# A change to a kernel

A Trainium2 kernel in raw Bass. Each change is traced through the code before it is run; then its result is given, and at the end why.

## The inputs

From the reference program:

~~~python
kernel_name = 'mk_vit_tower_d1_tok_img768_r4_f00210'
~~~

The reference program's inputs, by name, type and shape:

~~~text
x: float32 [16, 3, 64, 64]
L0_tok_W0: float32 [64, 48]
L0_tok_b0: float32 [64]
L0_tok_W1: float32 [64, 192]
L0_tok_b1: float32 [64]
L0_tok_W2: float32 [64, 768]
L0_tok_b2: float32 [64]
L0_tok_Wf: float32 [192, 192]
L0_tok_bf: float32 [192]
L0_tok_idx0: int32 [4096]
L0_tok_idx1: int32 [1024]
L0_tok_idx2: int32 [256]
L0_attn_W_attn: float32 [192, 576]
L0_attn_b_attn: float32 [576]
L0_attn_W_proj: float32 [192, 192]
L0_attn_b_proj: float32 [192]
L0_ffn_weights_in: float32 [21, 192]
L0_ffn_weights_out: float32 [21, 192]
~~~

## The kernel

This version passes the check below. Parts that the changes do not touch are left out, as marked.

~~~python
import concourse.bass as bass
from concourse import mybir
from contextlib import ExitStack
B, CH, IMG = 16, 3, 64
GP, EMB = 16, 64
D = 3 * EMB
S = IMG * IMG // GP
P = 128
TT = S // P
NT = B * TT
H, HS = 12, 16
HALF = D // 2
F0, F1, F2 = CH, 4 * CH, 16 * CH
T1, T2 = S // 4, S // 16
NODES = 21
NP = 32
QD = 4
NQ = NT // QD
NH = NT // 2
KO = 6 * NODES
EPS = 1e-5
PARTS = 3
KQ = 6 * HS
KM = KQ + 2
G = 3
HG = H // G
SU = 9
SCALE = 0.25
class Image:
    def __init__(self, pair, off):
        self.pair, self.off = pair, off
        number = off if isinstance(pair, int) else None
        self.first, self.second, self.late, self.last = number == 0, number == 1, number == B - 2, number == B - 1
    def __add__(self, n):
        return Image(self.pair, self.off + n)
    def __sub__(self, n):
        return Image(self.pair, self.off - n)
    def count(self, per, more=0):
        return self.pair * (2 * per) + (self.off * per + more)
def vit_tower_kernel(nc, x0, x1, x2, ix0, ix1, ix2, w0, w1t, w2t, wft, bcol, bf,
# ... lines 41 to 43 left out
    ALU = mybir.AluOpType
    ACT = mybir.ActivationFunctionType
    AX = mybir.AxisListType
    ctx = ExitStack()
    with ctx:
        def sb(name, shape, dt=fp32):
            return ctx.enter_context(nc.sbuf_tensor(name, shape, dt))
        def sem(name):
            return ctx.enter_context(nc.semaphore(name))
        ID = sb("ID", [P, P])
        CARRY = sb("CARRY", [1, 2])
        IDB = sb("IDB", [P, P], bf16)
        MASKQ = sb("MASKQ", [P, 4, P], bf16)
# ... lines 57 to 59 left out
        WFS = sb("WFS", [EMB, 3, D])
        WA = sb("WA", [HALF, 2, 3 * D])
        WP = sb("WP", [HALF, 2, D])
        WIN = sb("WIN", [HALF, 2, NP])
        SEL = sb("SEL", [KO, PARTS])
        W6 = sb("W6", [KO, D], bf16)
        BC = sb("BC", [EMB, 3])
        BFB = sb("BFB", [P, D])
        BQK = sb("BQK", [HALF, 4])
        BV = sb("BV", [P, D])
        BP = sb("BP", [P, D])
# ... lines 71 to 73 left out
        CB = sb("CB", [P, D])
        C0 = sb("C0", [GP * F0, D])
        HT = sb("HT", [P, NT, D])
        ST = sb("ST", [P, NT, 6])
        MV = sb("MV", [P, NT, 2])
        VE = sb("VE", [P, NT])
        SD = sb("SD", [P, NT])
        RSTD = sb("RSTD", [P, NT])
        NMR = sb("NMR", [P, NT])
        XN = sb("XN", [P, TT, D])
        XNT = sb("XNT", [HALF, 2, S])
        PART = [sb(f"PART{i}", [HALF, 4, S], bf16) for i in range(PARTS)]
        RES = sb("RES", [HALF, 4, S])
        QS = [sb(f"QS{i}", [KM, H, S], bf16) for i in range(2)]
        KS = [sb(f"KS{i}", [KM, H, S], bf16) for i in range(2)]
        VA = [sb(f"VA{i}", [P, TT, H, 32]) for i in range(2)]
        MX = sb("MX", [P, TT, H])
        MP = sb("MP", [P, G, TT, 2, HG], bf16)
        MT = sb("MT", [2 * HG, G, S], bf16)
        OT = sb("OT", [P, 3, S])
        RC = sb("RC", [P, TT, H])
        ON = sb("ON", [P, TT, D])
        ONT = sb("ONT", [HALF, 2, S])
# ... lines 97 to 99 left out
        with ExitStack() as early:
            tok = lambda name, shape, dt=fp32: early.enter_context(nc.sbuf_tensor(name, shape, dt))
# ... lines 102 to 104 left out
            G0R = tok("G0R", [P, TT, B, GP * F0])
            G1R = tok("G1R", [P, B, HALF])
            G1T = tok("G1T", [HALF, 2, B, T1])
            G2T = tok("G2T", [F2, GP, B, T2])
            E1 = tok("E1", [EMB, B * T1])
            E2 = tok("E2", [EMB, B * T2])
            Z2 = tok("Z2", [P, 2, D])
            LH = tok("LH", [P, NT, P])
            RH = tok("RH", [P, B, D])
        WEX, WR = H2[0:KO, 0, :], H2[0:KO, 1, :]
        WPART = ON[0:KO, :, :].rearrange("p t d -> p (t d)").bitcast(bf16)[:, 0:PARTS * D].rearrange("p (n d) -> p n d", n=PARTS)
        PT = sb("PT", [P, SU, 512])
        X2 = sb("X2", [P, 2 * QD, D])
        X2T = [sb(f"X2T{i}", [HALF, 2, QD * P]) for i in range(2)]
        LGT = sb("LGT", [P, P])
        LG = sb("LG", [P, NT, NP])
        GE = sb("GE", [P, NT, NODES])
        SG = sb("SG", [P, NT, NODES])
        NS = sb("NS", [P, NT, NODES])
        RE = sb("RE", [P, NT, 22])
        QQ = sb("QQ", [P, NT, 10])
        QE = sb("QE", [P, NT, 12])
        CO = sb("CO", [P, NT, NODES])
        CR = sb("CR", [P, NT, NODES])
        C6 = sb("C6", [P, NT, KO], bf16)
        COT = [sb(f"COT{i}", [KO, QD * P], bf16) for i in range(2)]
        OUTS = sb("OUTS", [P, 4, 2 * D])
        BANK = [ctx.enter_context(nc.psum_tensor(f"bank{i}", [P, 512], fp32)) for i in range(8)]
        ld_idx, ld_const, ld_interp, ld_z2 = sem("ld_idx"), sem("ld_const"), sem("ld_interp"), sem("ld_z2")
        g2_in, g1_in = sem("g2_in"), sem("g1_in")
        g1r_ok, g0r_ok = sem("g1r_ok"), sem("g0r_ok")
        g0_in = [sem(f"g0_in{t}") for t in range(TT)]
        pe_a, pe_d = sem("pe_a"), sem("pe_d")
        act_a, dve_d = sem("act_a"), sem("dve_d")
        va_init = sem("va_init")
        stat, var_ok, sd_ok, rstd_ok, nmr_ok = sem("stat"), sem("var_ok"), sem("sd_ok"), sem("rstd_ok"), sem("nmr_ok")
        xn_ok, xt_ps, xnt_ok, qk_ps, p0_ok, r_ok, p1_ok, p2_ok = [
            sem(n) for n in ("xn_ok", "xt_ps", "xnt_ok", "qk_ps", "p0_ok", "r_ok", "p1_ok", "p2_ok")]
        stored, stacked = [sem(f"stored_{w}") for w in "qk"], sem("stacked")
        v_ps, v_ok = sem("v_ps"), sem("v_ok")
        s_ps, max_ok, mh_ok, mp_ok, mt_ps, mt_ok = [
            sem(n) for n in ("s_ps", "max_ok", "mh_ok", "mp_ok", "mt_ps", "mt_ok")]
        st_ps, exp_ok, av_ps, ot_ok, m_in, cut_ok, carried = [sem(n) for n in ("st_ps", "exp_ok", "av_ps", "ot_ok", "m_in", "cut_ok", "carried")]
        t1_ps, rc_ok, on_ok, t2_ps, ont_ok, pj_ps, h2_ok = [
            sem(n) for n in ("t1_ps", "rc_ok", "on_ok", "t2_ps", "ont_ok", "pj_ps", "h2_ok")]
        w6_ok, x2p_ok, lgt_ok, lt_ps, ch_ok, cr_ok, cm_ok, c6_ok = [
            sem(n) for n in ("w6_ok", "x2p_ok", "lgt_ok", "lt_ps", "ch_ok", "cr_ok", "cm_ok", "c6_ok")]
        st2_ok, mv2_ok, mvh_ok = sem("st2_ok"), sem("mv2_ok"), sem("mvh_ok")
        x2_ok, x2t_ps, x2t_ok, lg_ps, lg_ok, ge_ok, tree = [
            sem(n) for n in ("x2_ok", "x2t_ps", "x2t_ok", "lg_ps", "lg_ok", "ge_ok", "tree")]
        co_ok, cot_ps, cot_ok, o_ps, o_ok = [
            sem(n) for n in ("co_ok", "cot_ps", "cot_ok", "o_ps", "o_ok")]
        out_ok = [sem(f"out_ok{n}") for n in range(2)]
        N_CONST = 17
        S_BANK = [0, 1]
        T_BANK = [2, 3]
        O_BANK = [4, 5]
        MA, MB = 6, 7
        OUT_BANK = [2, 3, 6, 7]
        T1_BANK = [MA, O_BANK[1]]
        block = ctx.enter_context(nc.Block())
        @block.sync
        def _(sp):
            for t, src in ((I2, ix2), (I1, ix1), (I0, ix0)):
                sp.dma_start(t[:, :], src).then_inc(ld_idx, 16)
            sp.dma_start(ID[:, :], identf).then_inc(ld_const, 16)
            sp.dma_start(W2S[:, :, :], w2t.rearrange("(g f) e -> f g e", g=GP)).then_inc(ld_const, 16)
            sp.dma_start(W1S[:, :, :], w1t.rearrange("(g f) e -> f g e", g=2)).then_inc(ld_const, 16)
            sp.dma_start(WFS[:, :, :], wft.rearrange("(l e) o -> e l o", l=3)).then_inc(ld_const, 16)
# ... lines 174 to 191 left out
            def step(b, par, has_front, has_own=True):
                def fixed(value):
                    return value if isinstance(value, int) else sp.snap(value)
                f = b + 1
                image, half, whole = fixed(f.count(1)), fixed(f.count(2, 1)), fixed(f.count(2, 2))
                in_dram = fixed(f.count(16 * PARTS, 16 * PARTS))
                in_rows = [fixed(b.count(G, g + 1)) for g in range(G)] if has_own else None
                view = parts[bass.ds(image, 1), :, :, :, :].rearrange("a n (w m) p s -> (a n) w (m p s)", w=2) if has_front else None
                def store(w, n):
                    if has_front:
                        sp.wait_ge((p0_ok, p1_ok, p2_ok)[n], half if w == 0 else whole)
                        sp.dma_start(parts[bass.ds(image, 1), n, 2 * w:2 * w + 2, :, :].rearrange("a m p s -> p (a m) s"),
                                     PART[n][:, 2 * w:2 * w + 2, :]).then_inc(stored[w], 16)
                def load(w, dst):
                    if has_front:
                        sp.wait_ge(stored[w], in_dram)
                        row = 0
                        for n in (3, 2, 1):
                            src = view[0:n, w, :] if w else view[3 - n:4 - n, w, :].broadcast_to([n, H * HS * S])
                            sp.dma_start(dst[row:row + n * HS, :, :].rearrange("r h s -> r (h s)"),
                                         src.rearrange("n (d c) -> n d c", d=HS)).then_inc(stacked, 16)
                            row += n * HS
                def maxima(g):
                    if has_own:
                        sp.wait_ge(mt_ok, in_rows[g])
                        sp.dma_start(QS[par][KQ:KM, HG * g:HG * (g + 1), :],
                                     MT[:, g, :]).then_inc(m_in, 16)
                store(0, 0)
                store(0, 1)
                maxima(0)
                store(0, 2)
                store(1, 0)
                store(1, 1)
                load(0, QS[1 - par])
                store(1, 2)
                maxima(1)
                load(1, KS[1 - par])
                maxima(2)
            step(Image(0, -1), 1, True, False)
            step(Image(0, 0), 0, True)
            step(Image(0, 1), 1, True)
            with sp.Fori(1, B // 2 - 1) as i:
                step(Image(i, 0), 0, True)
                step(Image(i, 1), 1, True)
            step(Image(0, B - 2), 0, True)
            step(Image(0, B - 1), 1, False)
            for k in range(NT // 4):
                sp.wait_ge(o_ok, 2 * k + 2)
                sp.dma_start(out[4 * k * P:(4 * k + 4) * P, :].rearrange("(t p) d -> p t d", p=P),
                             OUTS[:, 2 * (k % 2):2 * (k % 2) + 2, :].rearrange("p a (t d) -> p (a t) d", d=D)).then_inc(out_ok[k % 2], 16)
            for n in range(2):
                sp.wait_ge(out_ok[n], 16 * (NT // 8))
        @block.gpsimd
        def _(pool):
            pool.wait_ge(ld_idx, 48)
            for j in range(2):
                pool.indirect_dma_start(G2[:, j, :], None, x2, bass.IndirectOffsetOnAxis(ap=I2[:, j:j + 1], axis=0)).then_inc(g2_in, 16)
            for j in range(GP // 2):
                pool.indirect_dma_start(G1[:, j, :], None, x1, bass.IndirectOffsetOnAxis(ap=I1[:, j:j + 1], axis=0)).then_inc(g1_in, 16)
            for t in range(TT):
                for g in range(GP):
# ... lines 253 to 264 left out
            def low(b, w):
                pool.wait_ge(p1_ok, b.count(2, w + 1))
                pool.tensor_tensor(PART[2][:, 2 * w:2 * w + 2, :], RES[:, 2 * w:2 * w + 2, :], PART[1][:, 2 * w:2 * w + 2, :],
                                   ALU.subtract).then_inc(p2_ok, 1)
            def causal(b, g, own):
# ... lines 270 to 272 left out
                pool.wait_ge(exp_ok, b.count(SU, 3 * g + 2 + own))
                pool.tensor_tensor(CARRY[:, 1:2], CARRY[:, 0:1], CARRY[:, 0:1], ALU.add).then_inc(carried, 1)
                for r in ([0, 1], [2])[own]:
                    n = 2 if r < 2 else 4
# ... lines 277 to 279 left out
            def step(b, has_front, has_back):
                if has_back:
                    causal(b - 1, 2, 0)
                if has_front:
                    low(b + 1, 0)
                if has_back:
                    causal(b - 1, 2, 1)
                if has_front:
                    low(b + 1, 1)
                for g in range(2):
                    causal(b, g, 0)
                    causal(b, g, 1)
# ... lines 292 to 302 left out
            for k in range(NQ):
                pool.wait_ge(nmr_ok, 2 if k < NQ - 1 else 3)
                if k >= 2:
                    pool.wait_ge(x2t_ps, k - 1)
# ... lines 307 to 310 left out
        def _(act):
            act.wait_ge(ld_const, 16 * N_CONST)
            job = 0
            def a_bank():
                return BANK[job % 4]
            for b in range(B):
                act.wait_ge(pe_a, job + 1)
                nc.scalar.copy(G2T[:, :, b, :], a_bank()[0:F2, 0:2 * P].rearrange("f (g t) -> f g t", t=T2)).then_inc(act_a, 1)
                job += 1
            act.wait_ge(pe_a, job + 1)
            nc.scalar.activation(E2[:, :], a_bank()[0:EMB, 0:B * T2], ACT.Identity, bias=BC[:, 2:3]).then_inc(act_a, 1)
            job += 1
            act.wait_ge(pe_a, job + 1)
            nc.scalar.copy(Z2[:, :, :], a_bank()[:, 0:2 * D].rearrange("p (a d) -> p a d", a=2)).then_inc(act_a, 1)
            job += 1
            for c in range(2):
# ... lines 327 to 329 left out
            act.wait_ge(dve_d, 6)
            nc.scalar.copy(RH[0:GP * F0, :, :], C0[:, :].rearrange("p (a d) -> p a d", a=1).broadcast_to([GP * F0, B, D])).then_inc(act_a, 1)
            act_extra = 1
            for t in range(TT):
# ... lines 334 to 340 left out
            def front(b):
                act.wait_ge(xt_ps, b.count(1, 1))
                nc.scalar.copy(XNT[:, :, :], BANK[MB][0:HALF, :].rearrange("p (k s) -> p k s", k=2)).then_inc(xnt_ok, 1)
            def first_part(b, w):
                act.wait_ge(qk_ps, b.count(2, w + 1))
                if not b.first:
                    act.wait_ge(stored[w], b.count(16 * PARTS))
                for m in range(2):
                    ins = nc.scalar.activation(PART[0][:, 2 * w + m, :], BANK[MB][0:HALF, m * S:(m + 1) * S],
                                               ACT.Identity, bias=BQK[:, 2 * w + m:2 * w + m + 1])
                ins.then_inc(p0_ok, 1)
            def middle(b, w):
                act.wait_ge(r_ok, b.count(2, w + 1))
                nc.scalar.copy(PART[1][:, 2 * w:2 * w + 2, :], RES[:, 2 * w:2 * w + 2, :]).then_inc(p1_ok, 1)
            def outputs_t(b):
                act.wait_ge(t2_ps, b.count(1, 1))
                nc.scalar.copy(ONT[:, :, :], BANK[MA][0:HALF, :].rearrange("p (k s) -> p k s", k=2)).then_inc(ont_ok, 1)
            def out_group(b, late):
                if not b.first and not late:
                    act.wait_ge(t1_ps, b.count(2))
                if late:
                    act.wait_ge(av_ps, b.count(3, 3))
                    nc.scalar.copy(OT[:, 2, :], BANK[O_BANK[1]][:, 0:S]).then_inc(ot_ok, 1)
                else:
                    act.wait_ge(av_ps, b.count(3, 2))
                    nc.scalar.copy(OT[:, 0:2, :], BANK[O_BANK[0]][:, :].rearrange("p (g s) -> p g s", g=2)).then_inc(ot_ok, 1)
            def exp(b, par, v):
                act.wait_ge(st_ps, b.count(SU, v + 1))
                if not b.first and v % 3 == 0:
                    act.wait_ge(av_ps, (b - 1).count(3, v // 3 + 1))
                nc.scalar.activation(PT[:, v, :], BANK[T_BANK[(SU * par + v) % 2]][:, :], ACT.Exp, scale=SCALE).then_inc(exp_ok, 1)
            def maxima(b, g):
                act.wait_ge(mt_ps, b.count(G, g + 1))
                bank = MA if g == 0 else MB
                nc.scalar.copy(MT[:, g, :], BANK[bank][0:2 * HG, 0:S // 2].bitcast(bf16)).then_inc(mt_ok, 1)
            def step(b, par, has_ahead, has_front, has_back, has_old):
                if has_front:
                    first_part(b + 1, 0)
                if has_back:
                    exp(b - 1, 1 - par, 6)
                    exp(b - 1, 1 - par, 7)
                    out_group(b - 1, False)
                if has_front:
                    middle(b + 1, 0)
                if has_back:
                    exp(b - 1, 1 - par, 8)
                maxima(b, 0)
                if has_front:
                    first_part(b + 1, 1)
                if has_front:
                    middle(b + 1, 1)
                if has_back:
                    out_group(b - 1, True)
                exp(b, par, 0)
                exp(b, par, 1)
                maxima(b, 1)
                exp(b, par, 2)
                if has_back:
                    outputs_t(b - 1)
                exp(b, par, 3)
                exp(b, par, 4)
                if has_ahead:
                    front(b + 2)
                exp(b, par, 5)
                maxima(b, 2)
            front(Image(0, 0))
# ... lines 407 to 409 left out
            front(Image(0, 1))
            step(Image(0, 0), 0, True, True, False, False)
            step(Image(0, 1), 1, True, True, True, False)
            with act.Fori(1, B // 2 - 1) as i:
                step(Image(i, 0), 0, True, True, True, True)
                step(Image(i, 1), 1, True, True, True, True)
            step(Image(0, B - 2), 0, False, True, True, True)
            step(Image(0, B - 1), 1, False, False, True, True)
            last = Image(0, B - 1)
            exp(last, 1, 6)
            exp(last, 1, 7)
            out_group(last, False)
            exp(last, 1, 8)
            act.wait_ge(var_ok, 2)
            lim = NT - QD
            nc.scalar.activation(SD[:, 0:lim], VE[:, 0:lim], ACT.Sqrt).then_inc(sd_ok, 1)
            out_group(last, True)
            def tokens_t(k):
                act.wait_ge(x2t_ps, k + 1)
                if k >= 2:
                    act.wait_ge(lg_ps, k - 1)
                for c in range(2):
                    nc.scalar.copy(X2T[k % 2][:, c, :], BANK[2 * (k % 2) + c][0:HALF, :]).then_inc(x2t_ok, 1)
            def logits_t(k):
                act.wait_ge(lg_ps, k + 1)
                if k >= 1:
                    act.wait_ge(lt_ps, k)
                nc.scalar.copy(LGT[:, :], BANK[MB][:, 0:P]).then_inc(lgt_ok, 1)
            def gelu(u):
                act.wait_ge(lg_ok, u + 1)
                rows = slice(u * NH, (u + 1) * NH)
                nc.scalar.activation(GE[:, rows, :], LG[:, rows, 0:NODES], ACT.Gelu).then_inc(ge_ok, 1)
            def coefficient_parts(u):
                rows = slice(u * NH, (u + 1) * NH)
                act.wait_ge(co_ok, u + 1)
                nc.scalar.copy(C6[:, rows, 0:3 * NODES].rearrange("p t (a n) -> p t a n", a=3),
                               CO[:, rows, :].rearrange("p t (a n) -> p t a n", a=1).broadcast_to([P, NH, 3, NODES])).then_inc(ch_ok, 1)
                act.wait_ge(cr_ok, u + 1)
                nc.scalar.copy(C6[:, rows, 3 * NODES:5 * NODES].rearrange("p t (a n) -> p t a n", a=2),
                               CR[:, rows, :].rearrange("p t (a n) -> p t a n", a=1).broadcast_to([P, NH, 2, NODES])).then_inc(cm_ok, 1)
            def coefficients_t(k):
                act.wait_ge(cot_ps, k + 1)
                if k >= 2:
                    act.wait_ge(o_ps, 2 * (k - 1))
                nc.scalar.copy(COT[k % 2][:, :], BANK[k % 2][0:KO, 0:QD * P // 2].bitcast(bf16)).then_inc(cot_ok, 1)
            tokens_t(0)
            tokens_t(1)
            logits_t(0)
            outputs_t(last)
            for k in range(2, NQ - 1):
                tokens_t(k)
                logits_t(k - 1)
            logits_t(NQ - 2)
            act.wait_ge(var_ok, 3)
            nc.scalar.activation(SD[:, lim:NT], VE[:, lim:NT], ACT.Sqrt).then_inc(sd_ok, 1)
            gelu(0)
            tokens_t(NQ - 1)
            logits_t(NQ - 1)
            coefficient_parts(0)
            coefficients_t(0)
            coefficients_t(1)
            gelu(1)
            coefficients_t(2)
            coefficients_t(3)
            coefficient_parts(1)
            for k in range(NQ // 2, NQ):
                coefficients_t(k)
        @block.vector
        def _(dve):
            dve.wait_ge(ld_const, 16 * N_CONST)
            job = 0
            def d_bank():
                return BANK[4 + job % 4]
            dve.wait_ge(g1_in, 16 * (GP // 2))
            nc.vector.tensor_copy(G1R[:, :, :].rearrange("p b (g f) -> p g b f", f=F1), G1[:, :, :].rearrange("p g (b f) -> p g b f", f=F1)).then_inc(g1r_ok, 1)
            for q in range(4):
                dve.wait_ge(pe_d, job + 1)
                nc.vector.tensor_copy(G1T[:, :, 4 * q:4 * q + 4, :],
                                      d_bank()[0:HALF, :].rearrange("p (b g t) -> p g b t", b=4, g=2)).then_inc(dve_d, 1)
                job += 1
            dve.wait_ge(pe_d, job + 1)
            nc.vector.tensor_tensor(CB[:, :], d_bank()[:, 0:D], BFB[:, :], ALU.add).then_inc(dve_d, 1)
            job += 1
            dve.wait_ge(pe_d, job + 1)
# ... lines 494 to 496 left out
            for q in range(B // 2):
                dve.wait_ge(pe_d, job + 1)
                nc.vector.tensor_tensor(RH[T1:P, 2 * q:2 * q + 2, :], d_bank()[T1:P, 0:2 * D].rearrange("p (b d) -> p b d", b=2),
                                        CB[T1:P, :].rearrange("p (a d) -> p a d", a=1).broadcast_to([T1, 2, D]), ALU.add).then_inc(dve_d, 1)
                job += 1
            done = 0
            for t in range(TT):
# ... lines 504 to 506 left out
                for q in range(B // 2):
# ... lines 508 to 512 left out
                    for b in (2 * q, 2 * q + 1):
                        nc.vector.bn_stats(ST[:, TT * b + t, :], HT[:, TT * b + t, :]).then_inc(stat, 1)
                        done += 1
            dve.wait_ge(stat, NT)
            for k in range(NT):
                nc.vector.bn_aggr(MV[:, k, :], ST[:, k, :]).then_inc(stat, 1)
            def variances(lo, hi):
                nc.vector.tensor_scalar(VE[:, lo:hi], MV[:, lo:hi, 1], EPS, None, ALU.add).then_inc(var_ok, 1)
            def rstd(round_, lo, hi):
                dve.wait_ge(sd_ok, round_)
                nc.vector.reciprocal(RSTD[:, lo:hi], SD[:, lo:hi]).then_inc(rstd_ok, 1)
                dve.wait_ge(rstd_ok, round_)
                nc.vector.scalar_tensor_tensor(NMR[:, lo:hi], MV[:, lo:hi, 0], -1.0, RSTD[:, lo:hi], ALU.mult, ALU.mult).then_inc(nmr_ok, 1)
# ... lines 526 to 563 left out
            def normalise(b, t):
                dve.wait_ge(t1_ps, b.count(2, t + 1))
                o = BANK[T1_BANK[t]][:, 0:3 * P].rearrange("p (h c) -> p h c", h=H)
                nc.vector.reciprocal(RC[:, t, :], o[:, :, HS]).then_inc(rc_ok, 1)
                dve.wait_ge(rc_ok, b.count(2, t + 1))
                nc.vector.tensor_tensor(ON[:, t, :].rearrange("p (h c) -> p h c", h=H), o[:, :, 0:HS],
                                        RC[:, t, :].rearrange("p (h a) -> p h a", a=1).broadcast_to([P, H, HS]), ALU.mult).then_inc(on_ok, 1)
            def minus_max(b, g):
# ... lines 572 to 577 left out
                nc.vector.scalar_tensor_tensor(MP[:, g, :, 1, :], mx, -1.0, MP[:, g, :, 0, :], ALU.mult, ALU.subtract).then_inc(mp_ok, 1)
            def residual(b):
                dve.wait_ge(pj_ps, b.count(1, 1))
                hv = HT[:, bass.ds(b.count(TT), TT), :]
                nc.vector.tensor_tensor(H2[:, :, :], BANK[MA][:, 0:2 * D].rearrange("p (t d) -> p t d", t=2), hv, ALU.add).then_inc(h2_ok, 1)
            def residual_bias(b):
                hv = HT[:, bass.ds(b.count(TT), TT), :]
                dve.wait_ge(h2_ok, b.count(2, 1))
                nc.vector.tensor_tensor(H2[:, :, :], H2[:, :, :], BP[:, :].rearrange("p (a d) -> p a d", a=1).broadcast_to([P, 2, D]),
                                        ALU.add).then_inc(h2_ok, 1)
                dve.wait_ge(h2_ok, b.count(2, 2))
                for t in range(TT):
                    nc.vector.bn_stats(ST2[:, t, :], H2[:, t, :]).then_inc(st2_ok, 1)
                dve.wait_ge(st2_ok, b.count(2, 2))
                nc.vector.tensor_scalar(hv, H2[:, :, :], 1.0, None, ALU.mult)
                for t in range(TT):
                    nc.vector.bn_aggr(MV2[:, t, :], ST2[:, t, :]).then_inc(mv2_ok, 1)
                dve.wait_ge(mv2_ok, b.count(2, 2))
                nc.vector.tensor_scalar(MV[:, bass.ds(b.count(TT), TT), :], MV2[:, :, :], 1.0, None, ALU.mult).then_inc(mvh_ok, 1)
            def step(b, par, has_ahead, has_front, has_back, has_old):
                row_max(b, par, 0)
                row_max(b, par, 1)
                if has_front:
                    rest(b + 1, 0)
                row_max(b, par, 2)
                minus_max(b, 0)
                row_max(b, par, 3)
                if has_front:
                    rest(b + 1, 1)
                row_max(b, par, 4)
                if has_old:
                    residual(b - 2)
                row_max(b, par, 5)
                minus_max(b, 1)
                if has_back:
                    normalise(b - 1, 0)
                    normalise(b - 1, 1)
                row_max(b, par, 6)
                if has_ahead:
                    norm(b + 2)
                row_max(b, par, 7)
                if has_front:
                    values(b + 1, 1 - par)
                row_max(b, par, 8)
                minus_max(b, 2)
                if has_old:
                    residual_bias(b - 2)
            dve.wait_ge(nmr_ok, 1)
            norm(Image(0, 0))
# ... lines 627 to 639 left out
            for n in range(1, PARTS):
                dve.wait_ge(w6_ok, 4 + n)
                nc.vector.scalar_tensor_tensor(W6[:, :], WPART[:, n, :], SEL[:, n:n + 1], W6[:, :], ALU.mult, ALU.add).then_inc(w6_ok, 1)
            step(Image(0, 0), 0, True, True, False, False)
            step(Image(0, 1), 1, True, True, True, False)
            with dve.Fori(1, B // 2 - 1) as i:
                step(Image(i, 0), 0, True, True, True, True)
                step(Image(i, 1), 1, True, True, True, True)
            step(Image(0, B - 2), 0, False, True, True, True)
            step(Image(0, B - 1), 1, False, False, True, True)
            dve.wait_ge(mvh_ok, B - 2)
            lim = NT - QD
            variances(0, lim)
            residual(Image(0, B - 2))
            residual_bias(Image(0, B - 2))
            rstd(2, 0, lim)
            def norm2(k):
                dve.wait_ge(nmr_ok, 2 if k < NQ - 1 else 3)
                if k >= 2:
                    dve.wait_ge(x2t_ps, k - 1)
                for j in range(QD * k, QD * k + 2):
                    ins = nc.vector.tensor_scalar(X2[:, j % (2 * QD), :], HT[:, j, :], RSTD[:, j:j + 1], NMR[:, j:j + 1], ALU.mult, ALU.add)
                ins.then_inc(x2_ok, 1)
            links = [0]
            def link(ins):
                links[0] += 1
                ins.then_inc(tree, 1)
                dve.wait_ge(tree, links[0])
            def walk(u):
                rows = slice(u * NH, (u + 1) * NH)
                dve.wait_ge(lt_ps, (u + 1) * NQ // 2)
                nc.vector.tensor_copy(LG[:, rows, :], BANK[O_BANK[u]][:, :].rearrange("p (t n) -> p t n", t=NH)).then_inc(lg_ok, 1)
                dve.wait_ge(lg_ok, u + 1)
                nc.vector.tensor_scalar(SG[:, rows, :], LG[:, rows, 0:NODES], 0.0, None, ALU.is_gt).then_inc(tree, 1)
                nc.vector.tensor_scalar(NS[:, rows, :], LG[:, rows, 0:NODES], 0.0, None, ALU.is_le).then_inc(tree, 1)
                links[0] += 2
                link(nc.vector.memset(RE[:, rows, 0:1], 1.0))
                for lo, hi in ((0, 1), (1, 3), (3, 7), (7, 10)):
                    kids = RE[:, rows, 2 * lo + 1:2 * hi + 1].rearrange("p t (n c) -> p t n c", c=2)
                    nc.vector.tensor_tensor(kids[:, :, :, 0], RE[:, rows, lo:hi], NS[:, rows, lo:hi], ALU.mult).then_inc(tree, 1)
                    links[0] += 1
                    link(nc.vector.tensor_tensor(kids[:, :, :, 1], RE[:, rows, lo:hi], SG[:, rows, lo:hi], ALU.mult))
                link(nc.vector.reduce_sum(RE[:, rows, 21:22].rearrange("p t a -> p (t a)"), RE[:, rows, 15:20], AX.X))
                link(nc.vector.tensor_scalar(RE[:, rows, 20:21], RE[:, rows, 21:22], -1.0, 6.0, ALU.mult, ALU.add))
            def coefficients(u):
                rows = slice(u * NH, (u + 1) * NH)
                dve.wait_ge(ge_ok, u + 1)
                nc.vector.tensor_tensor(QE[:, rows, 0:11], RE[:, rows, 10:21], GE[:, rows, 10:21], ALU.mult).then_inc(tree, 1)
                nc.vector.memset(CO[:, rows, 0:1], 0.0).then_inc(tree, 1)
                links[0] += 2
                link(nc.vector.tensor_tensor(QQ[:, rows, :], RE[:, rows, 0:10], GE[:, rows, 0:10], ALU.mult))
                nc.vector.tensor_tensor(QE[:, rows, 11:12], QQ[:, rows, 9:10], SG[:, rows, 9:10], ALU.mult).then_inc(tree, 1)
                kids = CO[:, rows, 1:21].rearrange("p t (n c) -> p t n c", c=2)
                nc.vector.tensor_tensor(kids[:, :, :, 0], QQ[:, rows, :], NS[:, rows, 0:10], ALU.mult).then_inc(tree, 1)
                links[0] += 2
                link(nc.vector.tensor_tensor(kids[:, :, 0:9, 1], QQ[:, rows, 0:9], SG[:, rows, 0:9], ALU.mult))
                nc.vector.reduce_sum(CO[:, rows, 20:21].rearrange("p t a -> p (t a)"), QE[:, rows, :], AX.X).then_inc(co_ok, 1)
                dve.wait_ge(ch_ok, u + 1)
                nc.vector.tensor_tensor(CR[:, rows, :], CO[:, rows, :], C6[:, rows, 0:NODES], ALU.subtract).then_inc(cr_ok, 1)
                dve.wait_ge(cm_ok, u + 1)
                nc.vector.tensor_tensor(C6[:, rows, 5 * NODES:], CR[:, rows, :], C6[:, rows, 3 * NODES:4 * NODES], ALU.subtract).then_inc(c6_ok, 1)
            def output(k):
                for j in range(2 * k, 2 * k + 2):
                    dve.wait_ge(o_ps, j + 1)
                    if j >= 4:
                        dve.wait_ge(out_ok[j // 2 % 2], 16 * (j // 4))
                    nc.vector.tensor_tensor(OUTS[:, j % 4, :], BANK[OUT_BANK[j % 4]][:, 0:2 * D], HT[:, 2 * j:2 * j + 2, :].rearrange("p t d -> p (t d)"),
                                            ALU.add).then_inc(o_ok, 1)
            norm2(0)
            normalise(Image(0, B - 1), 0)
            normalise(Image(0, B - 1), 1)
            norm2(1)
            norm2(2)
            residual(Image(0, B - 1))
            residual_bias(Image(0, B - 1))
            dve.wait_ge(mvh_ok, B)
            variances(lim, NT)
            for k in range(3, 6):
                norm2(k)
            walk(0)
            norm2(NQ - 2)
            rstd(3, lim, NT)
            norm2(NQ - 1)
            coefficients(0)
            walk(1)
            coefficients(1)
            for k in range(NQ):
                output(k)
        @block.tensor
        def _(pe):
            pe.wait_ge(ld_const, 16 * N_CONST)
            ja, jd = 0, 0
            def a_bank():
                if ja >= 4:
                    pe.wait_ge(act_a, ja - 3 + (1 if ja >= 20 + 4 else 0))
                return BANK[ja % 4]
            def d_bank():
                if jd >= 4:
                    pe.wait_ge(dve_d, jd - 3)
                return BANK[4 + jd % 4]
            pe.wait_ge(g2_in, 32)
            for b in range(B):
# ... lines 742 to 840 left out
            def scores(b, par, u):
# ... lines 842 to 849 left out
                if r == 0:
                    for j in range(HG):
                        h = HG * g + j
                        nc.tensor.matmul(bank[:, j * P:(j + 1) * P], QS[par][0:KQ, h, 0:P], KS[par][0:KQ, h, 0:P], start=j == 0, stop=False)
                    nc.tensor.matmul(bank[:, :], IDB[:, :], MASKQ[:, :, :].rearrange("p a k -> p (a k)"), start=False, stop=True).then_inc(s_ps, 1)
                else:
                    for j in range(2):
                        h = HG * g + 2 * (r - 1) + j
                        nc.tensor.matmul(bank[:, j * S:(j + 1) * S], QS[par][0:KQ, h, P:S], KS[par][0:KQ, h, :], start=j == 0, stop=False)
                    nc.tensor.matmul(bank[:, :].rearrange("p (h k) -> p h k", h=2)[:, :, P:S], IDB[:, :], MASKQ[:, 0:2, :],
                                     start=False, stop=True).then_inc(s_ps, 1)
            def max_t(b, g, has_ahead=False):
                pe.wait_ge(mp_ok, b.count(G, g + 1))
                bank = MA if g == 0 else MB
# ... lines 864 to 872 left out
                if g > 0 and b.last:
                    pe.wait_ge(mt_ok, b.count(G, 0 if g == 1 else 2))
                for t in range(TT):
                    ins = nc.tensor.transpose(BANK[bank][0:2 * HG, t * P // 2:(t + 1) * P // 2].bitcast(bf16),
                                              MP[:, g, t, :, :].rearrange("p a h -> p (a h)"), IDB[:, :])
                ins.then_inc(mt_ps, 1)
            def scores_t(b, par, v):
                if b.first:
                    if v >= 2:
                        pe.wait_ge(exp_ok, v - 1)
                else:
                    pe.wait_ge(exp_ok, b.count(SU, v - 1))
                bank = BANK[T_BANK[(SU * par + v) % 2]]
                g, r = v // 3, v % 3
                if r == 0:
                    pe.wait_ge(m_in, b.count(G * 16, 16 * (g + 1)))
                if r < 2:
                    for j in range(2):
                        h = HG * g + 2 * r + j
                        ins = nc.tensor.matmul(bank[:, j * S:(j + 1) * S], KS[par][:, h, 0:P], QS[par][:, h, :], start=j == 0, stop=j == 1)
                else:
                    for j in range(HG):
                        h = HG * g + j
                        ins = nc.tensor.matmul(bank[:, j * P:(j + 1) * P], KS[par][:, h, P:S], QS[par][:, h, P:S], start=j == 0, stop=j == HG - 1)
                ins.then_inc(st_ps, 1)
            def weighted(b, par, g):
                pe.wait_ge(cut_ok, b.count(SU, 3 * g + 3))
                if g == 0 and not b.first:
                    pe.wait_ge(ot_ok, (b - 1).count(2, 1))
                if g == 2 and not b.first:
                    pe.wait_ge(on_ok, b.count(2))
                if g == 0:
                    pe.wait_ge(v_ok, b.count(1, 1))
                bank = BANK[O_BANK[g // 2]]
                c = (g % 2) * S
                for j in range(4):
                    nc.tensor.matmul(bank[32 * j:32 * j + 32, c:c + S], VA[par][:, 0, 4 * g + j, :],
                                     PT[:, 3 * g + j // 2, (j % 2) * S:(j % 2 + 1) * S], start=True, stop=False, skip_group_check=True)
                for j in range(4):
                    ins = nc.tensor.matmul(bank[32 * j:32 * j + 32, c + P:c + S], VA[par][:, 1, 4 * g + j, :],
                                           PT[:, 3 * g + 2, j * P:(j + 1) * P], start=False, stop=True, skip_group_check=True)
                ins.then_inc(av_ps, 1)
            def out_t(b, t):
                pe.wait_ge(ot_ok, b.count(2, 2))
                if t == 1:
                    pass
                elif b.first:
                    pe.wait_ge(mt_ok, b.count(G, G + 1))
                else:
                    pe.wait_ge(h2_ok, (b - 1).count(2, 1))
                for g in range(3):
                    ins = nc.tensor.transpose(BANK[T1_BANK[t]][:, g * P:(g + 1) * P], OT[:, g, t * P:(t + 1) * P], ID[:, :])
                ins.then_inc(t1_ps, 1)
            def on_t(b):
                pe.wait_ge(on_ok, b.count(2, 2))
                for k in range(2):
                    for t in range(TT):
                        ins = nc.tensor.transpose(BANK[MA][0:HALF, k * S + t * P:k * S + (t + 1) * P], ON[:, t, k * HALF:(k + 1) * HALF], ID[:, :])
                ins.then_inc(t2_ps, 1)
            def project(b):
                pe.wait_ge(ont_ok, b.count(1, 1))
                if not b.last and not b.late:
                    pe.wait_ge(mt_ok, b.count(G, 2 * G + 1))
                for t in range(TT):
                    for k in range(2):
                        ins = nc.tensor.matmul(BANK[MA][:, t * D:(t + 1) * D], ONT[:, k, t * P:(t + 1) * P], WP[:, k, :], start=k == 0, stop=k == 1)
                ins.then_inc(pj_ps, 1)
            def step(b, par, has_ahead, has_front, has_back, has_old):
                if has_front:
                    qk(b + 1, 0)
                pe.wait_ge(stacked, b.count(6 * 16, 6 * 16))
                scores(b, par, 0)
                scores(b, par, 1)
                if has_back:
                    scores_t(b - 1, 1 - par, 6)
                    scores_t(b - 1, 1 - par, 7)
                    weighted(b - 1, 1 - par, 1)
                scores(b, par, 2)
                if has_back:
                    scores_t(b - 1, 1 - par, 8)
                if has_front:
                    qk(b + 1, 1)
                max_t(b, 0)
                scores(b, par, 3)
                scores(b, par, 4)
                if has_old:
                    project(b - 2)
                if has_back:
                    weighted(b - 1, 1 - par, 2)
                scores(b, par, 5)
                scores_t(b, par, 0)
                scores_t(b, par, 1)
                scores(b, par, 6)
                if has_back:
                    out_t(b - 1, 0)
                    out_t(b - 1, 1)
                scores_t(b, par, 2)
                max_t(b, 1)
                scores(b, par, 7)
                if has_front:
                    v_proj(b + 1)
                if has_back:
                    on_t(b - 1)
                scores(b, par, 8)
                scores_t(b, par, 3)
                scores_t(b, par, 4)
                if has_ahead:
                    xn_t(b + 2)
                scores_t(b, par, 5)
                max_t(b, 2, has_ahead)
                weighted(b, par, 0)
            xn_t(Image(0, 0))
            qk(Image(0, 0), 0)
            qk(Image(0, 0), 1)
            v_proj(Image(0, 0))
            xn_t(Image(0, 1))
            step(Image(0, 0), 0, True, True, False, False)
            step(Image(0, 1), 1, True, True, True, False)
            with pe.Fori(1, B // 2 - 1) as i:
                step(Image(i, 0), 0, True, True, True, True)
                step(Image(i, 1), 1, True, True, True, True)
            step(Image(0, B - 2), 0, False, True, True, True)
            step(Image(0, B - 1), 1, False, False, True, True)
            last = Image(0, B - 1)
            scores_t(last, 1, 6)
            scores_t(last, 1, 7)
            weighted(last, 1, 1)
            scores_t(last, 1, 8)
            project(Image(0, B - 2))
            weighted(last, 1, 2)
            def tokens_t(k):
                pe.wait_ge(x2_ok, k + 1)
                pe.wait_ge(x2p_ok, k + 1)
                if k == 0:
                    pe.wait_ge(max_ok, SU * B)
                elif k == 1:
                    pe.wait_ge(exp_ok, SU * B)
                else:
                    pe.wait_ge(x2t_ok, 2 * (k - 1))
                for c in range(2):
                    for j in range(QD):
                        ins = nc.tensor.transpose(BANK[2 * (k % 2) + c][0:HALF, j * P:(j + 1) * P],
                                                  X2[:, (QD * k + j) % (2 * QD), c * HALF:(c + 1) * HALF], ID[:, :])
                ins.then_inc(x2t_ps, 1)
            def logits(k):
                pe.wait_ge(x2t_ok, 2 * (k + 1))
                if k == 0:
                    pe.wait_ge(mt_ok, G * B)
                else:
                    pe.wait_ge(lgt_ok, k)
                for c in range(2):
                    for j in range(QD):
                        ins = nc.tensor.matmul(BANK[MB][NP * j:NP * (j + 1), 0:P], WIN[:, c, :], X2T[k % 2][:, c, j * P:(j + 1) * P],
                                               start=c == 0, stop=c == 1, skip_group_check=True)
                ins.then_inc(lg_ps, 1)
            def logits_back(k):
                pe.wait_ge(lgt_ok, k + 1)
                u = k // (NQ // 2)
                if k % (NQ // 2) == 0:
                    if u == 0:
                        pe.wait_ge(ot_ok, 2 * B - 1)
                    else:
                        pe.wait_ge(on_ok, 2 * B)
                c = k % (NQ // 2) * P
                nc.tensor.transpose(BANK[O_BANK[u]][:, c:c + P], LGT[:, :], ID[:, :]).then_inc(lt_ps, 1)
            tokens_t(0)
            out_t(last, 0)
            out_t(last, 1)
            tokens_t(1)
            logits(0)
            on_t(last)
            tokens_t(2)
            project(last)
            logits_back(0)
            logits(1)
            for k in range(3, NQ - 1):
                tokens_t(k)
                logits_back(k - 2)
                logits(k - 1)
            logits_back(NQ - 3)
            logits(NQ - 2)
            tokens_t(NQ - 1)
            logits_back(NQ - 2)
            logits(NQ - 1)
            logits_back(NQ - 1)
            def coefficients_t(k):
                pe.wait_ge(c6_ok, k // (NQ // 2) + 1)
                if k == 0:
                    pe.wait_ge(x2t_ok, 2 * NQ)
                elif k >= 2:
                    pe.wait_ge(cot_ok, k - 1)
                for j in range(QD):
                    ins = nc.tensor.transpose(BANK[k % 2][0:KO, j * P // 2:(j + 1) * P // 2].bitcast(bf16), C6[:, QD * k + j, :], IDB[:, :])
                ins.then_inc(cot_ps, 1)
            def output(k):
                pe.wait_ge(cot_ok, k + 1)
                for i in range(2):
                    j = 2 * k + i
                    if j == 2:
                        pe.wait_ge(h2_ok, 2 * B)
                    elif j == 3:
                        pe.wait_ge(lgt_ok, NQ)
                    elif j >= 4:
                        pe.wait_ge(o_ok, j - 3)
                    for t in range(2):
                        ins = nc.tensor.matmul(BANK[OUT_BANK[j % 4]][:, t * D:(t + 1) * D],
                                               COT[k % 2][:, (2 * i + t) * P:(2 * i + t + 1) * P], W6[:, :], start=True, stop=True)
                    ins.then_inc(o_ps, 1)
            pe.wait_ge(w6_ok, 4 + PARTS)
            for k in range(NQ):
                coefficients_t(k)
                if k:
# ... lines 1085 to 1096 left out
def kernel(x, L0_tok_W0, L0_tok_b0, L0_tok_W1, L0_tok_b1, L0_tok_W2, L0_tok_b2, L0_tok_Wf, L0_tok_bf,
# ... lines 1098 to 1103 left out
    def patches(p):
        h = IMG // p
        t = x.reshape(B, CH, h, p, h, p).transpose(2, 4, 0, 3, 5, 1)
        return t.reshape(h * h, B * p * p * CH)
    def by_width(a):
        return a.reshape(a.shape[:-1] + (2, H, HS)).swapaxes(-1, -2).reshape(a.shape)
# ... lines 1110 to 1136 left out
    args = [nc.dram_tensor(n, a.shape, mybir.dt.from_np(a.dtype), kind="ExternalInput").ap() for n, a in arrays.items()]
    out = nc.dram_tensor("out", (B * S, D), mybir.dt.float32, kind="ExternalOutput").ap()
    parts = nc.dram_tensor("parts", (B, PARTS, 4, HALF, S), mybir.dt.bfloat16, kind="Internal").ap()
# ... lines 1140 to 1143 left out
~~~

## The check

Each version is built for the chip and then run in the instruction-level simulator with its race detector on. The run must end, and the outputs must be finite and agree with the reference within bounds. A version can fail by a data race, a semaphore race, a deadlock, NaN or inf, wrong values, a read of memory that it has not written, or a refusal by the build. The simulator fills memory that was never written with NaN and refuses most reads of bytes that still belong to an earlier tile. The race detector takes semaphore waits and drains, with what follows from them, as order. Queue order serves between TensorE's matmuls and transposes, except in the row-tile case below; on another engine it does not order a compute instruction's write after an earlier compute instruction's read, whatever the distance. It also counts as data races, when nothing orders them, two engines on one PSUM bank and 32-partition quadrant, reads included; two matmuls from different row tiles of one tiling mode into one bank and quadrant; and two Pool instructions in which different Q7 cores both read or both write the same 16 partitions, the cores being counted from each operand's start partition. A wait on an engine's compute instruction covers its earlier compute instructions. Most reads of SBUF or PSUM bytes last written under another tensor's name are refused, padding included.

## Change 1, to the kernel above

~~~diff
--- before.py
+++ after.py
@@ -128,7 +128,6 @@
         CR = sb("CR", [P, NT, NODES])
         C6 = sb("C6", [P, NT, KO], bf16)
         COT = [sb(f"COT{i}", [KO, QD * P], bf16) for i in range(2)]
-        OUTS = sb("OUTS", [P, 4, 2 * D])
         BANK = [ctx.enter_context(nc.psum_tensor(f"bank{i}", [P, 512], fp32)) for i in range(8)]
         ld_idx, ld_const, ld_interp, ld_z2 = sem("ld_idx"), sem("ld_const"), sem("ld_interp"), sem("ld_z2")
         g2_in, g1_in = sem("g2_in"), sem("g1_in")
@@ -154,13 +153,15 @@
             sem(n) for n in ("x2_ok", "x2t_ps", "x2t_ok", "lg_ps", "lg_ok", "ge_ok", "tree")]
         co_ok, cot_ps, cot_ok, o_ps, o_ok = [
             sem(n) for n in ("co_ok", "cot_ps", "cot_ok", "o_ps", "o_ok")]
-        out_ok = [sem(f"out_ok{n}") for n in range(2)]
+        out_ok = sem("out_ok")
         N_CONST = 17
         S_BANK = [0, 1]
         T_BANK = [2, 3]
         O_BANK = [4, 5]
         MA, MB = 6, 7
         OUT_BANK = [2, 3, 6, 7]
+        def pair(k):
+            return 2 * ((k + 1) % 2) if k else 0
         T1_BANK = [MA, O_BANK[1]]
         block = ctx.enter_context(nc.Block())
         @block.sync
@@ -235,12 +236,11 @@
                 step(Image(i, 1), 1, True)
             step(Image(0, B - 2), 0, True)
             step(Image(0, B - 1), 1, False)
-            for k in range(NT // 4):
+            for k in range(NQ):
                 sp.wait_ge(o_ok, 2 * k + 2)
-                sp.dma_start(out[4 * k * P:(4 * k + 4) * P, :].rearrange("(t p) d -> p t d", p=P),
-                             OUTS[:, 2 * (k % 2):2 * (k % 2) + 2, :].rearrange("p a (t d) -> p (a t) d", d=D)).then_inc(out_ok[k % 2], 16)
-            for n in range(2):
-                sp.wait_ge(out_ok[n], 16 * (NT // 8))
+                sp.dma_start(out[QD * k * P:QD * (k + 1) * P, :].rearrange("(t p) d -> p t d", p=P),
+                             HT[:, QD * k:QD * (k + 1), :]).then_inc(out_ok, 16)
+            sp.wait_ge(out_ok, 16 * NQ)
         @block.gpsimd
         def _(pool):
             pool.wait_ge(ld_idx, 48)
@@ -416,20 +416,15 @@
             step(Image(0, B - 2), 0, False, True, True, True)
             step(Image(0, B - 1), 1, False, False, True, True)
             last = Image(0, B - 1)
-            exp(last, 1, 6)
-            exp(last, 1, 7)
-            out_group(last, False)
-            exp(last, 1, 8)
+            lim = NT - QD
             act.wait_ge(var_ok, 2)
-            lim = NT - QD
             nc.scalar.activation(SD[:, 0:lim], VE[:, 0:lim], ACT.Sqrt).then_inc(sd_ok, 1)
-            out_group(last, True)
             def tokens_t(k):
                 act.wait_ge(x2t_ps, k + 1)
                 if k >= 2:
                     act.wait_ge(lg_ps, k - 1)
                 for c in range(2):
-                    nc.scalar.copy(X2T[k % 2][:, c, :], BANK[2 * (k % 2) + c][0:HALF, :]).then_inc(x2t_ok, 1)
+                    nc.scalar.copy(X2T[k % 2][:, c, :], BANK[pair(k) + c][0:HALF, :]).then_inc(x2t_ok, 1)
             def logits_t(k):
                 act.wait_ge(lg_ps, k + 1)
                 if k >= 1:
@@ -452,25 +447,32 @@
                 if k >= 2:
                     act.wait_ge(o_ps, 2 * (k - 1))
                 nc.scalar.copy(COT[k % 2][:, :], BANK[k % 2][0:KO, 0:QD * P // 2].bitcast(bf16)).then_inc(cot_ok, 1)
+            exp(last, 1, 6)
+            exp(last, 1, 7)
+            out_group(last, False)
+            exp(last, 1, 8)
             tokens_t(0)
+            out_group(last, True)
+            logits_t(0)
             tokens_t(1)
-            logits_t(0)
+            logits_t(1)
+            tokens_t(2)
             outputs_t(last)
-            for k in range(2, NQ - 1):
+            logits_t(2)
+            for k in range(3, NQ - 2):
                 tokens_t(k)
-                logits_t(k - 1)
-            logits_t(NQ - 2)
+                logits_t(k)
             act.wait_ge(var_ok, 3)
             nc.scalar.activation(SD[:, lim:NT], VE[:, lim:NT], ACT.Sqrt).then_inc(sd_ok, 1)
+            tokens_t(NQ - 2)
+            logits_t(NQ - 2)
             gelu(0)
             tokens_t(NQ - 1)
             logits_t(NQ - 1)
             coefficient_parts(0)
-            coefficients_t(0)
-            coefficients_t(1)
             gelu(1)
-            coefficients_t(2)
-            coefficients_t(3)
+            for k in range(NQ // 2):
+                coefficients_t(k)
             coefficient_parts(1)
             for k in range(NQ // 2, NQ):
                 coefficients_t(k)
@@ -650,8 +652,6 @@
             dve.wait_ge(mvh_ok, B - 2)
             lim = NT - QD
             variances(0, lim)
-            residual(Image(0, B - 2))
-            residual_bias(Image(0, B - 2))
             rstd(2, 0, lim)
             def norm2(k):
                 dve.wait_ge(nmr_ok, 2 if k < NQ - 1 else 3)
@@ -665,10 +665,12 @@
                 links[0] += 1
                 ins.then_inc(tree, 1)
                 dve.wait_ge(tree, links[0])
-            def walk(u):
+            def copy_logits(u):
                 rows = slice(u * NH, (u + 1) * NH)
                 dve.wait_ge(lt_ps, (u + 1) * NQ // 2)
                 nc.vector.tensor_copy(LG[:, rows, :], BANK[O_BANK[u]][:, :].rearrange("p (t n) -> p t n", t=NH)).then_inc(lg_ok, 1)
+            def walk(u):
+                rows = slice(u * NH, (u + 1) * NH)
                 dve.wait_ge(lg_ok, u + 1)
                 nc.vector.tensor_scalar(SG[:, rows, :], LG[:, rows, 0:NODES], 0.0, None, ALU.is_gt).then_inc(tree, 1)
                 nc.vector.tensor_scalar(NS[:, rows, :], LG[:, rows, 0:NODES], 0.0, None, ALU.is_le).then_inc(tree, 1)
@@ -701,26 +703,29 @@
             def output(k):
                 for j in range(2 * k, 2 * k + 2):
                     dve.wait_ge(o_ps, j + 1)
-                    if j >= 4:
-                        dve.wait_ge(out_ok[j // 2 % 2], 16 * (j // 4))
-                    nc.vector.tensor_tensor(OUTS[:, j % 4, :], BANK[OUT_BANK[j % 4]][:, 0:2 * D], HT[:, 2 * j:2 * j + 2, :].rearrange("p t d -> p (t d)"),
-                                            ALU.add).then_inc(o_ok, 1)
+                    h = HT[:, 2 * j:2 * j + 2, :].rearrange("p t d -> p (t d)")
+                    nc.vector.tensor_tensor(h, BANK[OUT_BANK[j % 4]][:, 0:2 * D], h, ALU.add).then_inc(o_ok, 1)
             norm2(0)
+            norm2(1)
+            residual(Image(0, B - 2))
+            residual_bias(Image(0, B - 2))
             normalise(Image(0, B - 1), 0)
             normalise(Image(0, B - 1), 1)
-            norm2(1)
             norm2(2)
+            norm2(3)
             residual(Image(0, B - 1))
             residual_bias(Image(0, B - 1))
             dve.wait_ge(mvh_ok, B)
             variances(lim, NT)
-            for k in range(3, 6):
-                norm2(k)
+            norm2(4)
+            norm2(5)
+            copy_logits(0)
+            rstd(3, lim, NT)
+            norm2(6)
+            norm2(7)
             walk(0)
-            norm2(NQ - 2)
-            rstd(3, lim, NT)
-            norm2(NQ - 1)
             coefficients(0)
+            copy_logits(1)
             walk(1)
             coefficients(1)
             for k in range(NQ):
@@ -994,24 +999,18 @@
             step(Image(0, B - 2), 0, False, True, True, True)
             step(Image(0, B - 1), 1, False, False, True, True)
             last = Image(0, B - 1)
-            scores_t(last, 1, 6)
-            scores_t(last, 1, 7)
-            weighted(last, 1, 1)
-            scores_t(last, 1, 8)
-            project(Image(0, B - 2))
-            weighted(last, 1, 2)
             def tokens_t(k):
                 pe.wait_ge(x2_ok, k + 1)
                 pe.wait_ge(x2p_ok, k + 1)
                 if k == 0:
                     pe.wait_ge(max_ok, SU * B)
-                elif k == 1:
+                elif k == 2:
                     pe.wait_ge(exp_ok, SU * B)
                 else:
-                    pe.wait_ge(x2t_ok, 2 * (k - 1))
+                    pe.wait_ge(x2t_ok, 2 * max(k - 1, 1))
                 for c in range(2):
                     for j in range(QD):
-                        ins = nc.tensor.transpose(BANK[2 * (k % 2) + c][0:HALF, j * P:(j + 1) * P],
+                        ins = nc.tensor.transpose(BANK[pair(k) + c][0:HALF, j * P:(j + 1) * P],
                                                   X2[:, (QD * k + j) % (2 * QD), c * HALF:(c + 1) * HALF], ID[:, :])
                 ins.then_inc(x2t_ps, 1)
             def logits(k):
@@ -1035,23 +1034,29 @@
                         pe.wait_ge(on_ok, 2 * B)
                 c = k % (NQ // 2) * P
                 nc.tensor.transpose(BANK[O_BANK[u]][:, c:c + P], LGT[:, :], ID[:, :]).then_inc(lt_ps, 1)
+            scores_t(last, 1, 6)
+            scores_t(last, 1, 7)
+            weighted(last, 1, 1)
+            scores_t(last, 1, 8)
             tokens_t(0)
+            project(Image(0, B - 2))
+            weighted(last, 1, 2)
+            logits(0)
+            tokens_t(1)
             out_t(last, 0)
             out_t(last, 1)
-            tokens_t(1)
-            logits(0)
+            logits(1)
+            logits_back(0)
+            tokens_t(2)
             on_t(last)
-            tokens_t(2)
+            logits(2)
+            tokens_t(3)
             project(last)
-            logits_back(0)
-            logits(1)
             for k in range(3, NQ - 1):
-                tokens_t(k)
                 logits_back(k - 2)
-                logits(k - 1)
+                logits(k)
+                tokens_t(k + 1)
             logits_back(NQ - 3)
-            logits(NQ - 2)
-            tokens_t(NQ - 1)
             logits_back(NQ - 2)
             logits(NQ - 1)
             logits_back(NQ - 1)
~~~

### Trace

1. Hunks in order.
   - `OUTS` is deleted. `out_ok` becomes one semaphore. `pair(k)` picks banks for the tail transposes.
   - Sync: eight stores straight from `HT`, with one final wait `16 * NQ`.
   - ACT tail: the second Sqrt moves ahead of the last exps. `tokens_t`, `logits_t` and `outputs_t` are re-interleaved. The third Sqrt moves between logits 5 and 6. `coefficients_t` moves after `gelu(1)`.
   - DVE tail: `residual(B-2)` moves after `norm2(1)`. `walk` is split into `copy_logits` and `walk`. `rstd(3)` moves before `norm2(6)`. `output` adds into `HT` in place.
   - PE tail: `tokens_t` uses `pair(k)` with new waits. `logits(k)` and `tokens_t(k+1)` are re-interleaved with `logits_back`.

2. Constants: S = 4096/16 = 256, TT = 2, NT = 32, QD = 4, NQ = 8, lim = 28. `pair` gives 0, 0, 2, 0, 2, 0, 2, 0 for k = 0..7, so the banks are 0/1 for k = 0, 1, 3, 5, 7 and 2/3 for k = 2, 4, 6.

3. Are banks 0/1 free for k = 0, 1, 3? For k = 0, `pe.wait_ge(max_ok, SU * B)` covers the DVE row maxima. For k = 1 the wait is `2 * max(0, 1)` = 2, meaning both ACT copies of k = 0. For k = 3 it is 4, the copies of k = 1. Banks 2/3 at k = 2 wait for `exp_ok` SU*B, all the exps; k = 4 waits 6, the copies of k = 2. The bank changes are closed by these waits.

4. Does the early second Sqrt block the last exps? It waits `var_ok` 2, from `variances(0, lim)` after `mvh_ok` B-2 = 14. Those come from the loop steps, whose last printed item is `residual_bias(b - 2)` for image 13. The printed lines there do not need exps 6 to 8 of the last image. Rows 0..27 are images 0..13, so the range matches.

5. PE start of the tail: scores_t 6, 7, weighted 1, scores_t 8, then `tokens_t(0)`, needing `x2_ok` 1 and `x2p_ok` 1. DVE gives the first after `rstd(2)`. Pool's half follows its step code (partly left out); `causal` waits on exps, and ACT issues exp 8 before `tokens_t(0)`. No cycle shows in the printed lines.

6. `project(Image(0, B - 2))` now follows `tokens_t(0)`. DVE runs `norm2(0)`, `norm2(1)`, then `residual(B-2)`, which waits `pj_ps` 15; `norm2(0)` already released the transpose. `out_t(last, 0)` waits `h2_ok` 2*14+1 = 29, the residual's read of bank MA. It also waits `ot_ok` 32, which ACT gives after `tokens_t(0)` and `weighted` 2. Closed.

7. k = 1 and 2. ACT `logits_t(1)` waits `lg_ps` 2 and `lt_ps` 1; PE issues logits(1), then logits_back(0). `tokens_t(2)` needs `x2_ok` 3: `norm2(2)` follows the normalises, which wait for out_t, issued earlier. `on_t` then writes MA after `on_ok` 32. ACT's `outputs_t` comes before `logits_t(2)`; PE's `on_t` comes before logits(2). These move.

8. k = 3 and 4. PE: tokens_t(3), project(last), back(1), logits(3), tokens_t(4), back(2), logits(4), tokens_t(5). ACT `logits_t(2)` needs `lt_ps` 2, back(1); `logits_t(3)` needs 3, back(2); `logits_t(4)` needs 4, back(3). tokens_t(4) needs `x2_ok` 5: `norm2(4)` after residual(last), whose `pj_ps` 16 is issued already. tokens_t(5) needs `norm2(5)`, which waits only for `x2t_ps` 4 beyond that. Both proceed, with `var_ok` 3 raised.

9. PE trip k = 5: `logits_back(3)`, `logits(5)`, `tokens_t(6)`. back(3) needs `lgt_ok` 4, given by logits_t(3). `logits(5)` needs `x2t_ok` 12 and `lgt_ok` 5; ACT provides these after back(3). Then `tokens_t(6)` waits `pe.wait_ge(x2_ok, k + 1)`, that is 7, so it needs DVE's `norm2(6)`.

10. Can DVE reach `norm2(6)`? Its order is `norm2(5)`, `copy_logits(0)`, `rstd(3, lim, NT)`, `norm2(6)`. `copy_logits(0)` waits `lt_ps` 4, which back(3) supplies. `rstd(3)` executes `dve.wait_ge(sd_ok, round_)` with 3. The third increment is ACT's Sqrt on `SD[:, lim:NT]`.

11. Can ACT reach that Sqrt? It stands after `for k in range(3, NQ - 2)`, i.e. k = 3, 4, 5. The last trip runs `logits_t(5)`, with `act.wait_ge(lg_ps, 6)` and, since k >= 1, `act.wait_ge(lt_ps, k)` = 5. `lg_ps` 6 comes from logits(5). `lt_ps` is raised only by `logits_back`, and its fifth increment is `logits_back(4)`.

12. Where does PE issue `logits_back(4)`? It is `logits_back(k - 2)` at k = 6, after trip 5's `tokens_t(6)`. PE's queue is therefore stopped at the `x2_ok` 7 wait with `lt_ps` at 4. The cycle is:
    - PE `tokens_t(6)` waits for DVE `norm2(6)`;
    - DVE `rstd(3)` waits for ACT's third Sqrt;
    - ACT `logits_t(5)` waits for PE `logits_back(4)`, which sits behind `tokens_t(6)`.

13. Could another increment break it? `x2_ok` is raised once per `norm2`, so it is 6 after norm2(0..5); Pool raises `x2p_ok` separately. Could `sd_ok` already be 3? An early Sqrt lies in left-out lines, but `rstd(2)` and `var_ok` 2 and 3 pair each round with one Sqrt; the two tail Sqrts are rounds 2 and 3. The Trainium skill allows TensorE only to pull weight loads ahead of matmuls, with matmuls in program order, so `logits_back(4)` cannot overtake. In the earlier code `norm2(NQ - 2)` stood before `rstd(3)`, and only tokens_t(7) depended on the third Sqrt. ACT then needed `lt_ps` 6, and PE issued back(5) before tokens_t(7). The move of `rstd(3)` ahead of `norm2(6)` is what closes the loop.

14. Remaining places. `output` writes `HT` in place through the same access pattern, and the store waits `o_ok` 2k+2, covering both pieces of its group. `out_ok` is waited on only at its total of 128, so no intermediate count is used. These come after the stuck point.

15. Weighing: the bank reuse before k = 5 is ordered by the waits of step 3, and no earlier race shows in the printed code. The three-engine cycle of step 12 holds on every schedule. The forecast is that the run stops with PE, ACT and DVE waiting on each other.

Verdict before the run: it deadlocks (chance of passing: 3 in 100).

### Result

The version deadlocked.

~~~text
DeadlockException: Deadlock detected!
simulate(): machine quiescent with 10 timeline(s) still parked — deadlock:
  Core 0: ACT waits for PE, PE waits for DVE, DVE waits for ACT.
  The program has branches, so an instruction said to be still to come may never run.
  Core 0: ACT is stuck at I-1250 (TensorCopy, kernel.py:432): lt_ps (Sem156) is 4 and must be >= 5. PE I-3675 (Matmult, kernel.py:1036) would add 1, but comes 10 instructions after I-3664, where PE is stuck; 3 more instructions would add to it.
  Core 0: PE is stuck at I-3664 (EventSemaphore, just before kernel.py:1013): x2_ok (Sem164) is 6 and must be >= 7. DVE I-2100 (TensorScalarPtr, kernel.py:661) would add 1, but comes 4 instructions after I-2094, where DVE is stuck; 1 more instruction would add to it.
  Core 0: DVE is stuck at I-2094 (Reciprocal, kernel.py:525): sd_ok (Sem117) is 2 and must be >= 3. ACT I-1252 (Activation, kernel.py:466) would add 1, but comes 2 instructions after I-1250, where ACT is stuck.
  Core 0: PL is stuck at I-773 (EventSemaphore, just before kernel.py:308): nmr_ok (Sem119) is 2 and must be >= 3. DVE I-2096 (TensorScalarPtr, kernel.py:527) would add 1, but comes 1 instruction after I-2094, where DVE is
~~~

## Trying a fix

Step 12 names this cycle: ACT at `lt_ps` 4 of 5, PE at `x2_ok` 6 of 7, DVE at `sd_ok` 2 of 3. Pool's `nmr_ok` 2 of 3 is a follower, cut in print. `norm2(6)` needs only round 2, so it must precede `rstd(3, lim, NT)`.

~~~diff
--- before.py
+++ after.py
@@ -721,6 +721,6 @@
             norm2(5)
             copy_logits(0)
+            norm2(6)
             rstd(3, lim, NT)
-            norm2(6)
             norm2(7)
             walk(0)
~~~

`norm2(6)` now raises `x2_ok` to 7 without the third Sqrt, so `tokens_t(6)` and `logits_back(4)` run, `lt_ps` reaches 5 and ACT reaches the Sqrt. `tokens_t(7)` then needs `norm2(7)`, which follows it, and `logits_t(6)` needs `logits_back(5)`, behind `tokens_t(7)`; neither closes a cycle. The remaining risk is a race in the never-run in-place `output` or in left-out Pool lines; the printed waits cover the bank reuse. Chance of passing: 90 in 100.

The patched version passed the check.

The run confirms that the swap cures the cycle and completes the tail, `output` into `HT` included; it was not run on a chip. It gives up one move: `rstd(3, lim, NT)` again follows `norm2(6)`, though still before `walk(0)`. "It must precede" is too strong: ACT's third Sqrt, which itself waits only for `var_ok` 3, could instead stand before `logits_t(5)`; no run tested that.

## Why change 1 failed

The rule comes from the code: an engine stopped at a wait does not reach its later instructions. Before the change, `norm2(NQ - 2)` stood ahead of `rstd(3, lim, NT)`, so the transposes of group 6 did not depend on the last Sqrt. A chip would hang too (not run); the Trainium skill's hang page names unsatisfiable semaphore waits as a usual cause.

The trace in hindsight. The forecast was right, and steps 9 to 12 decided it. The result settles step 13's doubt about a Sqrt in left-out lines, since `sd_ok` stood at 2. Step 5 rested partly on left-out Pool and `causal` lines; the stop at `tokens_t(6)` showed that the tail did start. The pass of the patched version bears out step 14, whose code the failing run did not reach.

To carry over. When the tail of a software pipeline is re-interleaved on several engines, list for each blocking wait which instruction raises it, and check that this instruction does not stand, on its own engine, behind a wait that leads back to the first; here the trip just before the late statistics round was the one to run by hand.
